# A change to a kernel

A Trainium2 kernel in raw Bass. Each change is traced through the code before it is run; then its result is given, and at the end why.

## The inputs

From the reference program:

~~~python
kernel_name = 'mk_gnn_resnorm_d4_gnn_r16_5b4d64'
~~~

The reference program's inputs, by name, type and shape:

~~~text
x: float32 [3125, 256]
src: int32 [100000]
dst: int32 [100000]
edge_attr_4: float32 [100000, 4]
edge_attr_8: float32 [100000, 8]
edge_weight: float32 [100000]
node_vec: float32 [3125]
L0_gnn_Wq: float32 [256, 256]
L0_gnn_bq: float32 [256]
L0_gnn_Wk: float32 [256, 256]
L0_gnn_bk: float32 [256]
L0_gnn_Wv: float32 [256, 256]
L0_gnn_bv: float32 [256]
L0_gnn_Wt: float32 [2, 8]
L0_gnn_bt: float32 [8]
L0_gnn_Wo: float32 [256, 256]
L0_gnn_bo: float32 [256]
L1_gnn_w1_s: float32 [64, 64]
L1_gnn_w1_v: float32 [64, 64]
L1_gnn_wsc_s: float32 [64, 64]
L1_gnn_wsc_v: float32 [64, 64]
L1_gnn_w2_s: float32 [128, 64]
L1_gnn_w2_v: float32 [128, 64]
L1_gnn_fc_w1: float32 [8, 64]
L1_gnn_fc_w2: float32 [64, 64]
L1_gnn_fc_w3: float32 [64, 256]
L1_gnn_g_s: float32 [64]
L1_gnn_g_v: float32 [64]
L2_gnn_Wq: float32 [256, 256]
L2_gnn_bq: float32 [256]
L2_gnn_Wk: float32 [256, 256]
L2_gnn_bk: float32 [256]
L2_gnn_Wv: float32 [256, 256]
L2_gnn_bv: float32 [256]
L2_gnn_Wo: float32 [256, 256]
L2_gnn_bo: float32 [256]
L3_gnn_W1: float32 [256, 256]
L3_gnn_b1: float32 [256]
L3_gnn_W2: float32 [256, 256]
L3_gnn_b2: float32 [256]
~~~

## The kernel

This version passes the check below. Parts that the changes do not touch are left out, as marked.

~~~python
from contextlib import ExitStack
import numpy as np
import concourse.bass as bass
from concourse import mybir
F32 = mybir.dt.float32
I32 = mybir.dt.int32
BF16 = mybir.dt.bfloat16
ALU = mybir.AluOpType
ACT = mybir.ActivationFunctionType
AX = mybir.AxisListType
P = 128
N_NODES = 3125
N_EDGES = 100000
D = 256
H = 8
DH = D // H
HC = DH + 1
AC = H * HC
# ... lines 19 to 23 left out
NB = NT + 1
PAD_KEY = NB * P - 1
Q = 4
ME = Q * P
NM = (E_PAD + NB * (ME - 1)) // ME
U = 4
NM += -NM % U
NMA = NM + 6
NEG = -1.0e30
LN_EPS = 1e-5
CREDIT = U
class Macro:
    def __init__(self, i, off, before=0, per=U):
        self.i, self.off, self.before, self.per = i, off, before, per
        self.u, self.v = off % per, off % 2
    def done(self, lag=0):
        return self.i * self.per + (self.off + 1 + CREDIT - lag + self.before)
    def turns(self, n, lag=0):
        return self.i * n + ((self.off // self.per + 1 - lag) * n + self.before // self.per * n)
    def index(self):
        return self.i * self.per + self.off
class Chain:
    def __init__(self, engine, sem):
        self.e, self.sem, self.n, self.i, self.per, self.at = engine, sem, 0, 0, 0, 0
    def __call__(self, ins):
        ins.then_inc(self.sem, 1)
        self.n += 1
        return self.n
    def wait(self, n=None):
        self.e.wait_ge(self.sem, self.i * self.per + (self.n if n is None else n))
    def enter(self, i, per):
        self.i, self.per, self.at = i, per, self.n
    def leave(self, times):
        assert self.n - self.at == self.per, (self.n - self.at, self.per)
        self.n = self.at + self.per * times
        self.i = self.per = 0
def top(ap):
    return ap.bitcast(BF16)[..., 1::2]
def bcast(ap, axis, shape):
    return ap.unsqueeze(axis).to_broadcast(shape)
def gnn_kernel(nc, io, out):
    ctx = ExitStack()
    with ctx:
        def sb(name, shape, dt=F32):
            return ctx.enter_context(nc.sbuf_tensor(name, shape, dt))
        def sem(name):
            return ctx.enter_context(nc.semaphore(name))
        def dram(name, shape, dt=F32):
            return nc.dram_tensor(name, shape, dt, kind="Internal").ap()
        WD, WS = 3, 16
        TT = NMA * Q
        recs = {"d": dram("rec_d", [P * TT, WD]), "s": dram("rec_s", [P * TT, WS])}
        kv0 = dram("kv0", [NB * P, 2 * D])
        y1 = dram("y1", [NB * P, D])
        kv2 = dram("kv2", [NB * P, 2 * D])
        x3 = dram("x3", [NB * P, D])
        iota = sb("iota", [P, P])
        iota26 = sb("iota26", [P, NB])
        pcol = sb("pcol", [P, 1])
        ident = sb("ident", [P, P])
        ones = sb("ones", [P, P])
        x_sb = sb("x_sb", [P, NB, D])
        qz = sb("qz", [P, NB, D])
        acc_raw = sb("acc", [P, NB, AC + D])
        qp = acc_raw[:, :, AC:AC + D].bitcast(BF16)
        m_run = sb("m_run", [P, NB, H])
        jmap = {"d": sb("jmap_d", [1, NMA], I32), "s": sb("jmap_s", [1, NMA], I32)}
        deg = sb("deg", [P, NB])
        rec = {"d": sb("rec_sb_d", [P, U, Q, WD + 1]), "s": sb("rec_sb_s", [P, U, Q, WS])}
        all_d = sb("all_d", [P, TT, WD])
        gat = sb("gat", [P, U, Q, 2 * D])
        oh = sb("oh", [P, U, Q, P])
        big = sb("big", [P, 4 * Q * D])
        work = sb("work", [P, 2432])
        tri = work[:, 0:P]
        small = sb("small", [P, 640])
        wts = sb("wts", [P, 3 * 2 * D])
        rows = sb("rows", [P, 3 * D])
        by_src = sb("by_src", [P, 3, EC + EC // (NM // U)])
        ps = ctx.enter_context(nc.psum_tensor("ps", [P, 8, 512], F32))
        sems = {}
        credits = []
        def S(name):
            if name not in sems:
                sems[name] = sem(name)
            return sems[name]
        T = nc.tensor
        V = nc.vector
        A = nc.scalar
        G = nc.gpsimd
        s_bar = sem("s_bar")
        the_vchain = Chain(None, S("c_vector"))
        def vchain(e):
            the_vchain.e = e
            return the_vchain
        bars = [0]
        programs = {k: [] for k in ("sync", "gpsimd", "scalar", "vector", "tensor")}
        def phase(**fns):
            bars[0] += 1
            meet = 5 * bars[0]
            for name, todo in programs.items():
                todo.append((fns.get(name), meet))
        ai = acc_raw[:, :, :].rearrange("p a b -> p (a b)")
        FREE = {"at": 0}
# ... lines 128 to 153 left out
        RH = 8
# ... lines 155 to 201 left out
        phase(sync=consts_sync, vector=consts_vector, gpsimd=consts_gpsimd)
# ... lines 203 to 293 left out
                def turn(i, at_i):
                    for h in range(2):
                        if at_i is not None:
                            e.wait_ge(slot_of[h], at_i * (16 * RH) + 16 * RH)
                        at = i * (2 * RH) + h * RH
                        for w, col in parts:
                            o = rr[:, h, :, w]
                            if w == 0:
                                o = o.bitcast(I32)
                            A.activation(o, col[:, bass.ds(at, RH)], ACT.Copy).then_inc(S("s_ring_d"), 1)
                        A.activation(pring[:, h * RH:(h + 1) * RH], pos_i[:, bass.ds(at, RH)], ACT.Copy)\
                            .then_inc(S("s_ring_d"), 1)
# ... lines 306 to 313 left out
                        e.sem_inc(S("s_gp"), 1)
# ... lines 315 to 352 left out
                e.sem_inc(S("s_gp"), 1)
# ... lines 354 to 368 left out
        phase(sync=load, vector=place, tensor=totals)
        fill_ring, scatter = write_by_dst()
        load, place, totals = sort("s")
        phase(sync=load, vector=place, tensor=totals, scalar=fill_ring, gpsimd=scatter)
# ... lines 373 to 375 left out
        def stages(tag, *names, credit=CREDIT):
            made = {}
            for n in names:
                made[n] = sem(f"{tag}_{n}")
                credits.append((made[n], credit))
            return made
# ... lines 382 to 389 left out
        def project(tag, n_chunks, zin, loads, groups, evac, out_dma=None, prepare=None, prep_ws=None):
# ... lines 391 to 398 left out
            def load(e):
                for dst_ap, src_ap in loads:
                    e.dma_start(dst_ap, src_ap).then_inc(s_w, 16)
                if out_dma is not None:
                    with e.Fori(0, NB // 2) as i:
                        for u in range(2):
                            m = Macro(i, u, before, 2)
                            at = e.snap(m.index())
# ... lines 407 to 418 left out
            def tensor(e):
                e.wait_ge(s_w, loaded)
                e.wait_ge(s_ready, ready)
                with e.Fori(0, NB // 2) as i:
                    for u in range(2):
# ... lines 424 to 426 left out
                        for c in range(n_chunks):
                            last = T.transpose(ps[:, u, c * P:(c + 1) * P], xs[:, u, c * P:(c + 1) * P],
# ... lines 429 to 432 left out
                        for b, c0, c1, terms in groups:
                            for n, (c, w) in enumerate(terms):
                                last = T.matmul(ps[:, 2 + 2 * u + b, c0:c1], xt[:, u, c * P:(c + 1) * P], w,
                                                start=(n == 0), stop=(n == len(terms) - 1))
                        last.then_inc(s["mm"], 1)
            def scalar(e):
                with e.Fori(0, NB // 2) as i:
                    for u in range(2):
                        m = Macro(i, u, before, 2)
                        e.wait_ge(s["turn"], m.done())
                        e.wait_ge(s["mm"], m.done(2))
                        A.activation(xt[:, u, 0:wide], ps[:, u, 0:wide], ACT.Copy).then_inc(s["xt"], 1)
            def vector(e):
                c = vchain(e)
                if prepare:
                    prepare(e, c)
                e.wait_ge(s_w, loaded)
                if prep_ws:
                    prep_ws(e, c)
                c.wait()
                e.sem_inc(s_ready, 1)
                with e.Fori(0, NB // 2) as i:
                    for u in range(2):
                        m = Macro(i, u, before, 2)
                        e.wait_ge(s["mm"], m.done())
                        if out_dma is not None:
                            e.wait_ge(s_out[u], Macro(i, u, kept, 2).turns(16, 1) + 1)
                        evac(e, m, ps[:, 2 + 2 * u:4 + 2 * u, :], stage[:, u, :]).then_inc(s["evac"], 1)
# ... lines 461 to 474 left out
        def layernorm(tag, before=None, after=None, roots=()):
# ... lines 476 to 501 left out
            def scalar(e):
                for n, t in enumerate(todo):
                    e.wait_ge(s_act[0], n + 1)
                    A.activation(t, t, ACT.Sqrt).then_inc(s_act[1], 1)
            return vector, scalar
        def macro_loops(ahead, first, body, after=None, start=0, side=None):
# ... lines 508 to 525 left out
        def attention(L, k, table):
# ... lines 527 to 529 left out
            if not timed:
                s_hm, s_hr = sem(f"a{L}_hm"), sem(f"a{L}_hr")
                credits.append((s_hr, 3))
            s_rec = [sem(f"a{L}_rec{u}") for u in range(U)]
            s_gat = [sem(f"a{L}_gat{u}") for u in range(U)]
            s_go = sem(f"a{L}_go")
            cB = sem(f"a{L}_cB")
# ... lines 537 to 539 left out
            acc = acc_raw[:, :, 0:AC]
            r_sb = rec[k]
            oht = xs
            prod = big[:, 0:Q * D].rearrange("p (q c) -> p q c", q=Q)
            pvb = big[:, Q * D:Q * D + 2 * Q * AC].rearrange("p (u q c) -> p u q c", u=2, q=Q)
            col = lambda a, n: small[:, a:a + n]
            v4 = lambda a: a.rearrange("p (q h) -> p q h", q=Q)
            td, ab, sg, ln = (col(a, 4) for a in (0, 4, 8, 12))
            sc, t1, t2, sm = (col(a, 32) for a in (32, 64, 96, 128))
            ff = [col(a, 8) for a in (184, 416)]
            mq, mn, dd, mx = (col(a, 8) for a in (160, 168, 176, 192))
# ... lines 551 to 554 left out
            s3 = small[:, 288:336].bitcast(BF16)
            st3 = small[:, 336:400].bitcast(BF16)
            nh = [work[:, c:c + 256].bitcast(BF16) for c in (2048, 1024)]
            sel = small[:, 400:416].bitcast(BF16)
            bigI = work[:, 2304:2368].bitcast(BF16)
            identb = work[:, 2368:2432].bitcast(BF16)
            w0, w1, bt4 = rows[:, 0:8], rows[:, 8:16], rows[:, 16:48]
            bank7 = ps[:, 7, :]
            psQ = [ps[:, 1 + 2 * v * timed:3 + 2 * v * timed, :].rearrange("p b c -> p (b c)")
                   for v in range(2)]
            psO = [ps[:, 5 + v if timed else 3, 0:AC] for v in range(2)]
# ... lines 566 to 568 left out
            turned = ps[:, 0, 0:Q * P // 2].bitcast(BF16)
            q_lag, o_lag = (2, 2) if timed else (1, 1)
            r = recs["s"].rearrange("(p m q) w -> m p (q w)", p=P, q=Q)
            def record(e, m):
                at = e.snap(m.index() * Q)
# ... lines 574 to 582 left out
            def sync_a(e, m):
                at = e.snap(m.index())
# ... lines 585 to 601 left out
            def pool_a(e, m):
                have_record(e, m)
                e.wait_ge(s["pv"], m.done(U))
                e.sem_inc(S("s_gp"), 1)
                for q in range(Q):
                    e.indirect_dma_start(
                        out=gat[:, m.u, q, :], out_offset=None, in_=table,
                        in_offset=bass.IndirectOffsetOnAxis(ap=r_sb[:, m.u, q, 0:1].bitcast(I32), axis=0),
                    ).then_inc(s_gat[m.u], 16)
            def pool(e):
# ... lines 612 to 614 left out
                else:
                    def turn(e, M):
                        pool_a(e, M(AHEAD))
                        e.wait_ge(s_gat[M(0).u], M(0).turns(64))
                        weight_values(e, M(0), G)
                    macro_loops(AHEAD, pool_a, turn, start=START)(e)
            def transposes(e, m):
                e.wait_ge(s["oh"], m.done())
                e.wait_ge(s["oht"], m.done(1))
                for q in range(Q):
                    last = T.transpose(turned[:, q * P:(q + 1) * P], top(oh[:, m.u, q, :]), identb)
                last.then_inc(s["tr"], 1)
            def queries(e, m, some=range(Q), j=None):
                j = bucket(e, m) if j is None else j
                if some[0] == 0:
                    e.wait_ge(s["oht"], m.done())
                    e.wait_ge(s["prod"], m.done(q_lag))
                for q in some:
                    o = top(oht[:, m.v, q * P:(q + 1) * P])
                    to = psQ[m.v][:, q * D:(q + 1) * D]
                    T.matmul(to, o, qp[:, bass.ds(j, 1), 0:D], start=True, stop=False)
                    T.matmul(to, o, qp[:, bass.ds(j, 1), D:2 * D], start=False, stop=False)
                    last = T.matmul(to, o, top(qz[:, bass.ds(j, 1), :]), start=False, stop=True)
                if some[-1] == Q - 1:
                    last.then_inc(s["qx"], 1)
            def node_times(e, m):
# ... lines 641 to 644 left out
                for q in range(Q):
                    last = T.matmul(times[:, q, :], top(oht[:, m.v, q * P:(q + 1) * P]), tp[:, bass.ds(j, 1), :],
                                    start=True, stop=True)
                last.then_inc(s["tx"], 1)
            def maxima(e, m, z=None, ahead=None):
# ... lines 650 to 656 left out
                else:
# ... lines 658 to 667 left out
                    for q in range(Q):
                        last = T.matmul(bank7[:, 152 + q * H:160 + q * H], oht[:, m.v, q * P:(q + 1) * P], mn,
                                        start=True, stop=True)
                    last.then_inc(s["me"], 1)
            def sums(e, m, some=range(Q)):
                if some[0] == 0:
                    e.wait_ge(s["p"], m.done())
                    e.wait_ge(s["pv"], m.done())
                    e.wait_ge(s["flush"], m.done(o_lag))
                for q in some:
                    last = T.matmul(psO[m.v], oh[:, m.u, q, :], pvb[:, m.v, q, :], start=(q == 0), stop=(q == Q - 1))
                if some[-1] == Q - 1:
                    last.then_inc(s["sum"], 1)
            def node_scores(h, b, v):
                for q in range(Q):
                    c = q * H + h
                    T.matmul(ps[:, b, q * P:(q + 1) * P], sel[0:96, c:c + 1].to_broadcast([96, P]),
                             st3[0:96, :], start=(q == 0), stop=False)
                T.matmul(ps[:, b, :], bigI, nh[v], start=False, stop=True).then_inc(s_hm, 1)
            def tensor(e):
# ... lines 688 to 704 left out
                def turn(e, M):
                    if timed:
                        maxima(e, M(1), M(0))
                        sums(e, M(0), range(2, 3))
                        transposes(e, M(3))
                        sums(e, M(0), range(3, Q))
                        node_times(e, M(3))
                        queries(e, M(3))
                    else:
                        maxima(e, M(1), ahead=M(2))
                        transposes(e, M(3))
                        sums(e, M(0))
# ... lines 717 to 729 left out
            def act(e, m):
# ... lines 731 to 735 left out
                A.activation(pvb[:, m.v, :, :].rearrange("p q (h c) -> p q h c", c=HC)[:, :, :, DH],
                             v4(sm), ACT.Exp).then_inc(s["p"], 1)
                A.activation(ff[m.v], dd, ACT.Exp).then_inc(s["ef"], 1)
            def scalar(e):
                e.wait_ge(s_go, 1)
# ... lines 741 to 755 left out
                def turn(e, M):
                    if timed:
                        preload(e, M(1))
                        evac(e, M(3))
                        act(e, M(1))
                        record(e, M(1 + U))
                        log_times(e, M(2))
                    else:
                        act(e, M(1))
                        evac(e, M(3))
                macro_loops(0, None, turn, start=START, side=side.get("scalar"))(e)
            def one_hot(e, m, q):
                if q == 0:
                    have_record(e, m)
                    e.wait_ge(s["sum"], m.done(U))
                ins = V.tensor_scalar(oh[:, m.u, q, :], iota[:, :], r_sb[:, m.u, q, 1:2], None, ALU.is_equal)
                if q == Q - 1:
                    ins.then_inc(s["oh"], 1)
            def bucket(e, m):
                return e.value_load(jmap[k][0:1, bass.ds(m.index(), 1)], min_val=0, max_val=NB - 1)
# ... lines 776 to 798 left out
            def score_timed(c, e, a, z, nxt, b, y):
                e.wait_ge(s["qx"], a.done())
# ... lines 801 to 804 left out
                e.wait_ge(s["prod"], a.done())
# ... lines 806 to 817 left out
                V.tensor_reduce(mq, sc.rearrange("p (q h) -> p h q", q=Q), AX.X, ALU.max).then_inc(s["mq"], 1)
                if y:
                    add_sums(c, e, y, jy, k_fl)
                ja = bucket(e, a)
# ... lines 822 to 828 left out
                V.tensor_scalar(dg, ident[0:H, 0:H], mr, None, ALU.mult).then_inc(s["dg"], 1)
# ... lines 830 to 832 left out
                mj = m_run[:, bass.ds(ja, 1), :]
# ... lines 834 to 838 left out
                k_dd = c(V.tensor_tensor(dd, mj, mn, ALU.subtract))
                next(more)
                c.wait(k_dd)
                V.tensor_scalar(mj, mn, 1.0, None, ALU.mult).then_inc(s["f"], 1)
                next(more)
            def score_plain(c, e, a, _z, nxt, _b, y):
                e.wait_ge(s["qx"], a.done())
                multiply(e, a)
                jy = bucket(e, y) if y else None
                e.wait_ge(s["prod"], a.done())
# ... lines 849 to 860 left out
                V.tensor_tensor(s3[:, 64:96], r1, s3[:, 32:64], ALU.subtract).then_inc(s["s3"], 1)
                ja = bucket(e, a)
                if y:
                    k_fl = rescale(c, e, y, jy)
                for h in range(H):
                    e.wait_ge(s_hm, a.i * (U * H) + (a.off * H + h + 1))
                    V.tensor_reduce(mx[:, h:h + 1], ps[:, 4 + h % 3, :], AX.X, ALU.max)\
                        .then_inc(s_hr, 1)
                mj = m_run[:, bass.ds(ja, 1), :]
                e.wait_ge(s_hr, a.i * (U * H) + (a.off * H + H + 3))
                V.tensor_tensor(mn, mj, mx, ALU.max).then_inc(s["mq"], 1)
                if y:
                    add_sums(c, e, y, jy, k_fl)
                e.wait_ge(s["mq"], a.done())
                k_dd = c(V.tensor_tensor(dd, mj, mn, ALU.subtract))
                e.wait_ge(s["me"], a.done())
                c(V.tensor_tensor(v4(sm), v4(sc), v4(bank7[:, 152:184]), ALU.subtract))
                c.wait(k_dd)
                V.tensor_scalar(mj, mn, 1.0, None, ALU.mult).then_inc(s["f"], 1)
            def multiply(e, m):
                e.wait_ge(s_gat[m.u], m.turns(64))
                V.tensor_tensor(prod, psQ[m.v].rearrange("p (q c) -> p q c", q=Q), gat[:, m.u, :, 0:D],
                                ALU.mult).then_inc(s["prod"], 1)
            def weight_values(e, m, engine=V):
                e.wait_ge(s["p"], m.done())
                pw = pvb[:, m.v, :, :].rearrange("p q (h c) -> p q h c", c=HC)
                gv = gat[:, m.u, :, D:2 * D].rearrange("p q (h c) -> p q h c", c=DH)
                engine.tensor_tensor(pw[:, :, :, 0:DH], gv, pw[:, :, :, DH:HC].to_broadcast([P, Q, H, DH]),
                                ALU.mult).then_inc(s["pv"], 1)
            def rescale(c, e, m, j):
                aj = acc[:, bass.ds(j, 1), :].rearrange("p a (h c) -> p (a h) c", c=HC)
                e.wait_ge(s["ef"], m.done())
                e.wait_ge(s["flush"], m.done(1))
                return c(V.tensor_tensor(aj, aj, bcast(ff[m.v], 2, [P, H, HC]), ALU.mult))
            def add_sums(c, e, m, j, k_fl):
                aj = acc[:, bass.ds(j, 1), :].rearrange("p a (h c) -> p (a h) c", c=HC)
                c.wait(k_fl)
                e.wait_ge(s["sum"], m.done())
                V.tensor_tensor(aj, aj, psO[m.v].rearrange("p (h c) -> p h c", c=HC), ALU.add).then_inc(s["flush"], 1)
            def dve(e):
# ... lines 901 to 911 left out
                if timed:
                    e.sem_inc(S("c_nv"), 1)
                    c(V.memset(wts[:, :], 0.0))
                    e.wait_ge(S("s_wt"), 16 * 8)
                    left = small[:, 0:NB]
                    c(V.tensor_copy(tp[:, :, 0], deg[:, :]))
                    c.wait()
                    c(V.tensor_tensor(left, deg[:, :], tp[:, :, 0], ALU.subtract))
                    c.wait()
                    c(V.tensor_copy(tp[:, :, 1], left))
                    c.wait()
                    c(V.tensor_tensor(tp[:, :, 2], left, tp[:, :, 1], ALU.subtract))
                else:
                    c(V.tensor_scalar(bigI, ident[:, :], NEG, None, ALU.mult))
                    for b in range(3):
                        c(V.tensor_copy(sel[32 * b:32 * b + 32, :], ident[32 * b:32 * b + 32, 32 * b:32 * b + 32]))
                c.wait()
                e.sem_inc(s_go, 1)
                score = score_timed if timed else score_plain
                cc = Chain(e, cB)
                for m in range(AHEAD - 1):
                    for q in range(Q):
                        one_hot(e, Macro(0, m), q)
                if timed:
                    for _ in times_1(cc, e, Macro(0, 0)):
                        pass
                score(cc, e, Macro(0, 0), None, Macro(0, AHEAD - 1), Macro(0, 1), None)
                if START:
                    score(cc, e, Macro(0, 1), Macro(0, 0), Macro(0, 3), Macro(0, 2), None)
                first = cc.n
                per = cc_per[L]
                def turn(e, M):
                    c = Chain(e, cB)
                    z = M(START)
                    c.n = first + (z.off - START) * per
                    c.enter(z.i, U * per)
                    score(c, e, M(1 + START), z, M(AHEAD + START), M(2 + START), M(START - 1))
                    assert c.n - c.at == per, (L, c.n - c.at)
# ... lines 950 to 955 stand in the diff
        def qkv(tag, L, table):
            loads = []
            for n, x in enumerate("qkv"):
                loads.append((wk[:, :, n * D:(n + 1) * D], halves(io[f"L{L}_gnn_W{x}"])))
                loads.append((rows[:, n * D:(n + 1) * D], row_bcast(io[f"L{L}_gnn_b{x}"])))
            groups = [(0, 0, D, [(c, wk[:, c, 0:D]) for c in range(2)]),
                      (1, 0, 2 * D, [(c, wk[:, c, D:3 * D]) for c in range(2)])]
            def evac(e, m, pp, st):
                V.tensor_tensor(qz[:, bass.ds(m.index(), 1), :], pp[:, 0, 0:D], rows[:, 0:D], ALU.add)
                return V.tensor_tensor(st, pp[:, 1, :], rows[:, D:3 * D], ALU.add)
            project(tag, 2, x_sb, loads, groups, evac, store_rows(table, 2 * D))
        def add_to_x(e, m, pp, st):
            xj = x_sb[:, bass.ds(m.index(), 1), :]
            return V.tensor_tensor(xj, xj, pp[:, 0, 0:D], ALU.add)
        def out_proj(tag, L, prepare=None):
            def prep(e, c):
                if prepare:
                    prepare(e, c)
            def bias(e, c):
                c(V.tensor_tensor(x_sb[:, :, :], x_sb[:, :, :], bcast(rows[:, 0:D], 1, [P, NB, D]), ALU.add))
            loads = [(wk[:, :, 0:D], halves(io[f"L{L}_gnn_Wo"])), (rows[:, 0:D], row_bcast(io[f"L{L}_gnn_bo"]))]
            project(tag, 2, qz, loads, [(0, 0, D, [(c, wk[:, c, 0:D]) for c in range(2)])], add_to_x,
                    prepare=prep, prep_ws=bias)
        acc4 = acc_raw[:, :, 0:AC].rearrange("p j (h c) -> p j h c", c=HC)
        qz4 = qz[:, :, :].rearrange("p j (h c) -> p j h c", c=DH)
        def softmax_over_edges():
            gmax = small[:, 0:H]
            F = big[:, 0:NT * H]
            Fv = F.rearrange("p (j h) -> p j h", h=H)
            den = big[:, NT * H:2 * NT * H].rearrange("p (j h) -> p j h", h=H)
            part = small[:, 8:16]
            rz = small[:, 16:24]
            def vector(e):
                c = vchain(e)
                c(V.tensor_reduce(gmax, m_run[:, 0:NT, :].rearrange("p j h -> p h j"), AX.X, ALU.max))
                c.wait()
                V.tensor_tensor(Fv, m_run[:, 0:NT, :], bcast(gmax, 1, [P, NT, H]), ALU.subtract).then_inc(S("n0_f"), 1)
# ... lines 993 to 995 left out
                V.tensor_reduce(part, den.rearrange("p j h -> p h j"), AX.X, ALU.add).then_inc(S("n0_f"), 1)
# ... lines 997 to 1006 left out
            def scalar(e):
                e.wait_ge(S("n0_f"), 1)
                A.activation(F, F, ACT.Exp).then_inc(S("n0_e"), 1)
            def tensor(e):
                e.wait_ge(S("n0_f"), 2)
                T.matmul(ps[:, 7, 0:H], ones[:, :], part, start=True, stop=True).then_inc(S("n0_z"), 1)
# ... lines 1013 to 1018 left out
        phase(vector=v_ln, scalar=a_ln)
        INV_SQRT3 = 3.0 ** -0.5
        y_scale = MUL ** -0.5
        def layer1():
# ... lines 1023 to 1025 left out
            w_zero = sem("p1_zero")
# ... lines 1027 to 1044 left out
            def clear(e):
                V.memset(wts[:, 0:4 * P], 0.0).then_inc(w_zero, 1)
# ... lines 1047 to 1050 left out
            s_rec = [sem(f"e1_rec{u}") for u in range(U)]
            s_gat = [sem(f"e1_gat{u}") for u in range(U)]
            cB = sem("e1_cB")
            r_sb = rec["s"]
# ... lines 1055 to 1057 left out
            at = work[0:8, 0:512]
# ... lines 1059 to 1070 left out
            acc = acc_raw[:, :, 0:2 * D]
            def sync_a(e, m):
                i = e.snap(m.index())
                e.wait_ge(s["msg"], m.done(U))
                r = recs["s"].rearrange("(p m q) w -> m p (q w)", p=P, q=Q)
                e.dma_start(r_sb[:, m.u, :, :].rearrange("p q w -> p (q w)"),
                            r[bass.ds(i, 1)].rearrange("a p c -> p (a c)")).then_inc(s_rec[m.u], 16)
# ... lines 1078 to 1081 left out
            def pool_a(e, m):
                e.wait_ge(s_rec[m.u], m.turns(16))
                e.wait_ge(s["msg"], m.done(U))
                e.sem_inc(S("s_gp"), 1)
                for q in range(Q):
                    e.indirect_dma_start(
                        out=rows_y[m.u][:, q, :], out_offset=None, in_=y1,
                        in_offset=bass.IndirectOffsetOnAxis(ap=r_sb[:, m.u, q, 0:1].bitcast(I32), axis=0),
                    ).then_inc(s_gat[m.u], 16)
            def transposes(e, m):
                e.wait_ge(s_rec[m.u], m.turns(16))
                e.wait_ge(s["g2"], m.done(1))
                for q in range(Q):
                    last = T.transpose(ps[0:8, 0, q * P:(q + 1) * P], r_sb[:, m.u, q, 6:14], ident[:, :])
                last.then_inc(s["tr"], 1)
            def layer_1(e, m):
                e.wait_ge(s["at"], m.done())
                e.wait_ge(s["g1"], m.done(1))
                T.matmul(ps[0:64, 1, :], fc1, at, start=True, stop=True).then_inc(s["h1"], 1)
            def layer_2(e, m):
                e.wait_ge(s["g1"], m.done())
                e.wait_ge(s["g2"], m.done(1))
                e.sem_inc(S("s_pe"), 1)
                T.matmul(ps[0:64, 0, :], fc2, h1, start=True, stop=True).then_inc(s["h2"], 1)
            def layer_3(e, m):
                e.wait_ge(s["g2"], m.done())
                e.wait_ge(s["wr"], m.done(1))
                for q in range(Q):
                    last = T.matmul(psW[:, q].rearrange("p k n -> p (k n)"), h2[:, q * P:(q + 1) * P], fc3,
                                    start=True, stop=True)
                last.then_inc(s["w"], 1)
            def sums(e, m, q):
                if q == 0:
                    e.wait_ge(s["oh"], m.done())
                    e.wait_ge(s["msg"], m.done())
                    e.wait_ge(s["flush"], m.done(2))
                T.matmul(psDeg[m.v], top(oh[:, m.u, q, :]), top(ones[:, 0:1]), start=(q == 0), stop=(q == Q - 1))
                ins = T.matmul(ps[:, 5 + m.v, :], oh[:, m.u, q, :],
                               msg[m.v][:, q].rearrange("p c h n -> p (c h n)"),
                               start=(q == 0), stop=(q == Q - 1))
                if q == Q - 1:
                    ins.then_inc(s["sum"], 1)
            def tensor(e):
                e.wait_ge(S("e1_fc"), 48)
                e.wait_ge(S("e1_go"), 1)
                for m in range(2):
                    for part in (transposes, layer_1, layer_2, layer_3):
                        part(e, Macro(0, m))
                def turn(e, M):
                    transposes(e, M(2))
                    sums(e, M(0), 0)
                    layer_1(e, M(2))
                    sums(e, M(0), 1)
                    layer_2(e, M(2))
                    sums(e, M(0), 2)
                    sums(e, M(0), 3)
                    layer_3(e, M(2))
                macro_loops(0, None, turn)(e)
            def act(e, m):
                e.wait_ge(s["tr"], m.done())
                e.wait_ge(s["h1"], m.done(1))
                A.activation(at, ps[0:8, 0, :], ACT.Copy).then_inc(s["at"], 1)
                e.wait_ge(s["h1"], m.done())
                e.wait_ge(s["h2"], m.done(1))
                A.activation(h1, ps[0:64, 1, :], ACT.Silu, scale=8.0 ** -0.5).then_inc(s["g1"], 1)
                e.wait_ge(s["h2"], m.done())
                e.wait_ge(s["w"], m.done(1))
                A.activation(h2, ps[0:64, 0, :], ACT.Silu, scale=MUL ** -0.5).then_inc(s["g2"], 1)
                e.wait_ge(s["w"], m.done())
                e.wait_ge(s["wr"], m.done(1))
                for q in range(Q):
                    last = A.activation(wac[:, q], psW[:, q, 0:3:2, :], ACT.Copy, scale=r_sb[:, m.u, q, 2:3])
                last.then_inc(s["wac"], 1)
            def one_hot(e, m, q):
                if q == 0:
                    e.wait_ge(s_rec[m.u], m.turns(16))
                    e.wait_ge(s["sum"], m.done(U))
                ins = V.tensor_scalar(oh[:, m.u, q, :], iota[:, :], r_sb[:, m.u, q, 1:2], None, ALU.is_equal)
                if q == Q - 1:
                    ins.then_inc(s["oh"], 1)
            def messages(c, e, m, nxt):
# ... lines 1163 to 1167 left out
                e.wait_ge(s_gat[m.u], m.turns(64))
# ... lines 1169 to 1177 left out
                e.wait_ge(s["sum"], m.done(2))
# ... lines 1179 to 1188 left out
            def add_sums(c, e, m):
                j = e.value_load(jmap["s"][0:1, bass.ds(m.index(), 1)], min_val=0, max_val=NB - 1)
                e.wait_ge(s["flush"], m.done(1))
                e.wait_ge(s["sum"], m.done())
                dj, aj = deg[:, bass.ds(j, 1)], acc[:, bass.ds(j, 1), :]
                V.tensor_tensor(dj, dj, psDeg[m.v], ALU.add)
                V.tensor_tensor(aj, aj, ps[:, 5 + m.v, :], ALU.add).then_inc(s["flush"], 1)
            def dve(e):
# ... lines 1197 to 1200 left out
                e.sem_inc(S("e1_go"), 1)
# ... lines 1202 to 1204 left out
                cc = Chain(e, cB)
                messages(cc, e, Macro(0, 0), Macro(0, 2))
                per = cc.n
                def turn(e, M):
                    c = Chain(e, cB)
                    c.n = per * M(1).off
                    c.enter(M(1).i, U * per)
                    messages(c, e, M(1), M(3))
                    assert c.n - c.at == per
                    add_sums(c, e, M(0))
# ... lines 1215 to 1218 left out
            s_act = (sem("o1_go"), sem("o1_root"))
            def scale(e):
# ... lines 1221 to 1223 left out
                e.sem_inc(s_act[0], 1)
# ... lines 1225 to 1229 left out
            def root(e):
                e.wait_ge(s_act[0], 1)
                A.activation(deg[:, :], deg[:, :], ACT.Sqrt).then_inc(s_act[1], 1)
# ... lines 1233 to 1244 left out
            def rms(e, c, s_act):
# ... lines 1246 to 1250 left out
                c(V.tensor_reduce(st_[:, NB:2 * NB], sq[:, :, MUL:D], AX.X, ALU.add))
                c.wait()
                c(V.tensor_scalar(st_[:, NB:2 * NB], st_[:, NB:2 * NB], 1.0 / 3.0, None, ALU.mult))
                c.wait()
                rstd(e, c, s_act, 1, st_, 1.0 / MUL, tmp_)
                zs = qz[:, :, 0:MUL]
                zv = qz[:, :, MUL:D]
                c(V.tensor_tensor(zs, zs, bcast(st_[:, 0:NB], 2, [P, NB, MUL]), ALU.mult))
                c(V.tensor_tensor(zv, zv, bcast(st_[:, NB:2 * NB], 2, [P, NB, 3 * MUL]), ALU.mult))
                c.wait()
                c(V.tensor_tensor(zs, zs, bcast(rows[:, 0:MUL], 1, [P, NB, MUL]), ALU.mult))
                for d in range(3):
                    zd = qz[:, :, (d + 1) * MUL:(d + 2) * MUL]
                    c(V.tensor_tensor(zd, zd, bcast(rows[:, MUL:2 * MUL], 1, [P, NB, MUL]), ALU.mult))
                c.wait()
                xs_ = x_sb[:, :, 0:MUL]
                c(V.tensor_tensor(xs_, xs_, zs, ALU.add))
                for d in range(3):
                    xd = x_sb[:, :, MUL + d::3]
                    c(V.tensor_tensor(xd, xd, qz[:, :, (d + 1) * MUL:(d + 2) * MUL], ALU.add))
                c.wait()
                return 1
            v1_, a1_ = layernorm("l1", before=rms, roots=[small[:, 192:192 + 2 * NB]])
            phase(vector=v1_, scalar=a1_)
        layer1()
        def softmax_by_node(e, c):
            den = acc4[:, :, :, DH]
            c(V.tensor_scalar(den, den, 1e-30, None, ALU.max))
            c.wait()
            c(V.reciprocal(big[:, 0:NB * H].rearrange("p (j h) -> p j h", h=H), den))
            c.wait()
            rden = big[:, 0:NB * H].rearrange("p (j h) -> p j h", h=H)
            for h in range(H):
                c(V.tensor_tensor(qz4[:, :, h, :], acc4[:, :, h, 0:DH], bcast(rden[:, :, h], 2, [P, NB, DH]),
                                  ALU.mult))
# ... lines 1286 to 1292 stand in the diff
        def layer3():
            s = stages("e3", "rec", "oh", "sum", "flush")
            s_gat = [sem(f"e3_gat{u}") for u in range(U)]
            r_sb = rec["d"]
            acc = acc_raw[:, :, 0:D]
            def record(e, m):
                at = e.snap(m.index() * Q)
                e.wait_ge(s["sum"], m.done(U))
                A.activation(r_sb[:, m.u, :, 0:WD], all_d[:, bass.ds(at, Q), :], ACT.Copy).then_inc(s["rec"], 1)
            def sync(e):
                e.dma_start(x3.rearrange("(j p) c -> p j c", p=P), x_sb[:, :, :]).then_inc(S("e3_x"), 16)
                e.wait_ge(S("e3_x"), 16)
            def pool_a(e, m):
                e.wait_ge(s["rec"], m.done())
                e.wait_ge(s["sum"], m.done(U))
                e.sem_inc(S("s_gp"), 1)
                for q in range(Q):
                    e.indirect_dma_start(
                        out=gat[:, m.u, q, 0:D], out_offset=None, in_=x3,
                        in_offset=bass.IndirectOffsetOnAxis(ap=r_sb[:, m.u, q, 0:1].bitcast(I32), axis=0),
                    ).then_inc(s_gat[m.u], 16)
            def pool(e):
                e.wait_ge(S("e3_x"), 16)
                macro_loops(3, pool_a, lambda e, M: pool_a(e, M(3)))(e)
            def pe(e, m):
                e.wait_ge(s["oh"], m.done())
                e.wait_ge(s_gat[m.u], m.turns(64))
                e.wait_ge(s["flush"], m.done(2))
                for q in range(Q):
                    last = T.matmul(ps[:, 5 + m.v, 0:D], oh[:, m.u, q, :], gat[:, m.u, q, 0:D],
                                    start=(q == 0), stop=(q == Q - 1))
                last.then_inc(s["sum"], 1)
            def tensor(e):
                macro_loops(0, None, lambda e, M: pe(e, M(0)))(e)
            def dve_a(e, m):
                e.wait_ge(s["rec"], m.done())
                e.wait_ge(s["sum"], m.done(U))
                for q in range(Q):
                    last = V.tensor_scalar(oh[:, m.u, q, :], iota[:, :], r_sb[:, m.u, q, 1:2],
                                           r_sb[:, m.u, q, 2:3], ALU.is_equal, ALU.mult)
                last.then_inc(s["oh"], 1)
            def dve_b(e, m):
                j = e.value_load(jmap["d"][0:1, bass.ds(m.index(), 1)], min_val=0, max_val=NB - 1)
                e.wait_ge(s["flush"], m.done(1))
                e.wait_ge(s["sum"], m.done())
                aj = acc[:, bass.ds(j, 1), :]
                V.tensor_tensor(aj, aj, ps[:, 5 + m.v, 0:D], ALU.add).then_inc(s["flush"], 1)
            def dve(e):
                V.memset(acc, 0.0).then_inc(S("e3_z"), 1)
# ... lines 1342 to 1354 left out
            def bias(e, c):
# ... lines 1356 to 1362 left out
            def normalize(e, c, s_act):
# ... lines 1364 to 1371 left out
                e.sem_inc(s_act[0], 1)
# ... lines 1373 to 1400 left out
        def _(e):
            for counter, start in credits:
                e.sem_inc(counter, start)
# ... lines 1404 to 1449 left out
~~~

## The check

Each version is built for the chip and then run in the instruction-level simulator with its race detector on. The run must end, and the outputs must be finite and agree with the reference within bounds. A version can fail by a data race, a semaphore race, a deadlock, NaN or inf, wrong values, a read of memory that it has not written, or a refusal by the build. The simulator fills memory that was never written with NaN and refuses most reads of bytes that still belong to an earlier tile.

## Change 1, to the kernel above

~~~diff
--- before.py
+++ after.py
@@ -950,6 +950,261 @@
                 macro_loops(0, None, turn)(e)
             phase(sync=sync, gpsimd=pool, scalar=scalar, tensor=tensor, vector=dve)
         cc_per = {0: 16, 2: 7}
+        def attention_by_node(table):
+            s = stages("a2", "oh", "tr", "oht", "qx", "prod", "s3", "st", "sp", "mq", "me", "f", "ef", "p",
+                       "pv", "sum", "rs", "flush")
+            s_hm, s_hr = sem("a2_hm"), sem("a2_hr")
+            credits.append((s_hr, 3))
+            s_rec = [sem(f"a2_rec{u}") for u in range(U)]
+            s_gat = [sem(f"a2_gat{u}") for u in range(U)]
+            s_go = sem("a2_go")
+            cB = sem("a2_cB")
+            PAIRS = H // 2
+            acc = acc_raw[:, :, 0:AC]
+            r_sb = rec["s"]
+            oht = [work[:, u * 512:(u + 1) * 512] for u in range(U)]
+            nh = [wts[:, u * 256:(u + 1) * 256].bitcast(BF16) for u in range(U)]
+            st3 = [wts[0:24, 1024 + v * 256:1280 + v * 256].bitcast(BF16) for v in range(2)]
+            prod = big[:, 0:Q * D].rearrange("p (q c) -> p q c", q=Q)
+            pvb = big[:, Q * D:Q * D + 2 * Q * AC].rearrange("p (u q c) -> p u q c", u=2, q=Q)
+            away = big[:, 3136:3648].rearrange("p (q n) -> p q n", q=Q)
+            col = lambda a, n: small[:, a:a + n]
+            v4 = lambda a: a.rearrange("p (q h) -> p q h", q=Q)
+            s3 = [col(v * 96, 96).rearrange("p (q k h) -> p q k h", q=Q, k=3) for v in range(2)]
+            sm = col(192, 32)
+            mn, dd, mx = col(224, 8), col(232, 8), col(240, 8)
+            ff = [col(248 + 8 * v, 8) for v in range(2)]
+            sel = col(264, 4).bitcast(BF16)
+            sel_f = col(272, 8)
+            bigI = work[:, 2304:2368].bitcast(BF16)
+            identb = work[:, 2368:2432].bitcast(BF16)
+            turned = ps[:, 0, 0:256].bitcast(BF16)
+            scores = ps[0:24, 0, 256:512].bitcast(BF16)
+            psQ = ps[:, 1:3, :].rearrange("p b c -> p (b c)")
+            psH = [ps[:, 3 + 2 * v:5 + 2 * v, :] for v in range(2)]
+            psO = ps[:, 7, 0:AC]
+            at_edge = ps[:, 7, 288:288 + Q * H]
+            r = recs["s"].rearrange("(p m q) w -> m p (q w)", p=P, q=Q)
+            def load_record(e, m):
+                at = e.snap(m.index())
+                e.wait_ge(s["prod"], m.done(U))
+                e.dma_start(r_sb[:, m.u, :, :].rearrange("p q w -> p (q w)"),
+                            r[bass.ds(at, 1)].rearrange("a p c -> p (a c)")).then_inc(s_rec[m.u], 16)
+            sync = macro_loops(U, load_record, lambda e, M: load_record(e, M(U)), start=1)
+            def gather(e, m):
+                e.wait_ge(s_rec[m.u], m.turns(16))
+                e.wait_ge(s["pv"], m.done(U))
+                e.sem_inc(S("s_gp"), 1)
+                for q in range(Q):
+                    e.indirect_dma_start(
+                        out=gat[:, m.u, q, :], out_offset=None, in_=table,
+                        in_offset=bass.IndirectOffsetOnAxis(ap=r_sb[:, m.u, q, 0:1].bitcast(I32), axis=0),
+                    ).then_inc(s_gat[m.u], 16)
+            def weight_values(e, m):
+                e.wait_ge(s_gat[m.u], m.turns(64))
+                e.wait_ge(s["p"], m.done())
+                pw = pvb[:, m.v, :, :].rearrange("p q (h c) -> p q h c", c=HC)
+                gv = gat[:, m.u, :, D:2 * D].rearrange("p q (h c) -> p q h c", c=DH)
+                G.tensor_tensor(pw[:, :, :, 0:DH], gv, pw[:, :, :, DH:HC].to_broadcast([P, Q, H, DH]),
+                                ALU.mult).then_inc(s["pv"], 1)
+            def pool_turn(e, M):
+                weight_values(e, M(0))
+                gather(e, M(U))
+            pool = macro_loops(U, gather, pool_turn, start=1)
+            def bucket(e, m):
+                return e.value_load(jmap["s"][0:1, bass.ds(m.index(), 1)], min_val=0, max_val=NB - 1)
+            def turn_one_hots(e, m):
+                e.wait_ge(s["oh"], m.done())
+                e.wait_ge(s["oht"], m.done(1))
+                for q in range(Q):
+                    last = T.transpose(turned[:, q * P:(q + 1) * P], top(oh[:, m.u, q, :]), identb)
+                last.then_inc(s["tr"], 1)
+            def queries(e, m):
+                j = bucket(e, m)
+                e.wait_ge(s["oht"], m.done())
+                e.wait_ge(s["prod"], m.done(1))
+                for q in range(Q):
+                    o = top(oht[m.u][:, q * P:(q + 1) * P])
+                    to = psQ[:, q * D:(q + 1) * D]
+                    T.matmul(to, o, qp[:, bass.ds(j, 1), 0:D], start=True, stop=False)
+                    T.matmul(to, o, qp[:, bass.ds(j, 1), D:2 * D], start=False, stop=False)
+                    last = T.matmul(to, o, top(qz[:, bass.ds(j, 1), :]), start=False, stop=True)
+                last.then_inc(s["qx"], 1)
+            def turn_scores(e, m):
+                e.wait_ge(s["s3"], m.done())
+                e.wait_ge(s["sp"], m.done(1))
+                for q in range(Q):
+                    last = T.transpose(scores[:, q * P:(q + 1) * P],
+                                       top(s3[m.v][:, q].rearrange("p k h -> p (k h)")), identb)
+                last.then_inc(s["st"], 1)
+            def node_scores(e, m, pair):
+                if pair == 0:
+                    e.wait_ge(s["sp"], m.done())
+                e.wait_ge(s_hr, m.i * (U * PAIRS) + (m.off * PAIRS + pair + 2))
+                to = psH[pair % 2]
+                for n in range(2):
+                    T.matmul(to[:, n, :], bigI, nh[m.u], start=True, stop=False)
+                for n in range(2):
+                    h = 2 * pair + n
+                    last = T.matmul(to[:, n, :], sel[0:24, h:h + 1].to_broadcast([24, P]), st3[m.v],
+                                    start=False, stop=True)
+                last.then_inc(s_hm, 1)
+            def maxima_at_edges(e, m):
+                e.wait_ge(s["mq"], m.done())
+                for q in range(Q):
+                    last = T.matmul(at_edge[:, q * H:(q + 1) * H], oht[m.u][:, q * P:(q + 1) * P], mn,
+                                    start=True, stop=True)
+                last.then_inc(s["me"], 1)
+            def sums(e, m, some):
+                if some[0] == 0:
+                    e.wait_ge(s["pv"], m.done())
+                    e.wait_ge(s["flush"], m.done(1))
+                for q in some:
+                    last = T.matmul(psO, oh[:, m.u, q, :], pvb[:, m.v, q, :], start=(q == 0), stop=(q == Q - 1))
+                if some[-1] == Q - 1:
+                    last.then_inc(s["sum"], 1)
+            def tensor_turn(e, M, start=False):
+                a, z = M(0), M(-1)
+                node_scores(e, a, 2)
+                if not start:
+                    sums(e, z, range(2))
+                node_scores(e, a, 3)
+                if not start:
+                    sums(e, z, range(2, Q))
+                maxima_at_edges(e, a)
+                node_scores(e, M(1), 0)
+                node_scores(e, M(1), 1)
+                turn_one_hots(e, M(3))
+                turn_scores(e, M(2))
+                queries(e, M(3))
+            def tensor(e):
+                m = [Macro(0, n) for n in range(3)]
+                e.wait_ge(s_go, 1)
+                turn_one_hots(e, m[0])
+                queries(e, m[0])
+                turn_one_hots(e, m[1])
+                turn_scores(e, m[0])
+                queries(e, m[1])
+                turn_one_hots(e, m[2])
+                turn_scores(e, m[1])
+                queries(e, m[2])
+                node_scores(e, m[0], 0)
+                node_scores(e, m[0], 1)
+                tensor_turn(e, lambda lag: Macro(0, lag), start=True)
+                macro_loops(0, None, lambda e, M: tensor_turn(e, lambda lag: M(1 + lag)))(e)
+            def one_hots(e, m):
+                e.wait_ge(s_rec[m.u], m.turns(16))
+                e.wait_ge(s["sum"], m.done(U))
+                for q in range(Q):
+                    A.activation(away[:, q, :], iota[:, :], ACT.Abs, scale=-1.0, bias=r_sb[:, m.u, q, 1:2])
+                A.activation(oh[:, m.u, :, :], away, ACT.Relu, scale=-1.0, bias=1.0).then_inc(s["oh"], 1)
+            def keep_one_hots(e, m):
+                e.wait_ge(s["tr"], m.done())
+                A.activation(nh[m.u], turned, ACT.Identity, scale=-1.0, bias=1.0)
+                A.activation(oht[m.u], turned, ACT.Copy).then_inc(s["oht"], 1)
+            def keep_scores(e, m):
+                e.wait_ge(s["st"], m.done())
+                A.activation(st3[m.v], scores, ACT.Copy).then_inc(s["sp"], 1)
+            def exponents(e, m):
+                e.wait_ge(s["f"], m.done())
+                e.wait_ge(s["sum"], m.done(2))
+                A.activation(pvb[:, m.v, :, :].rearrange("p q (h c) -> p q h c", c=HC)[:, :, :, DH],
+                             v4(sm), ACT.Exp).then_inc(s["p"], 1)
+                A.activation(ff[m.v], dd, ACT.Exp).then_inc(s["ef"], 1)
+            def scalar_turn(e, M):
+                one_hots(e, M(3))
+                exponents(e, M(0))
+                keep_one_hots(e, M(3))
+                keep_scores(e, M(2))
+            def scalar(e):
+                m = [Macro(0, n) for n in range(3)]
+                e.wait_ge(s_go, 1)
+                one_hots(e, m[0])
+                keep_one_hots(e, m[0])
+                one_hots(e, m[1])
+                keep_one_hots(e, m[1])
+                keep_scores(e, m[0])
+                one_hots(e, m[2])
+                keep_one_hots(e, m[2])
+                keep_scores(e, m[1])
+                macro_loops(0, None, scalar_turn, start=1)(e)
+            def multiply(e, m):
+                e.wait_ge(s_gat[m.u], m.turns(64))
+                e.wait_ge(s["qx"], m.done())
+                V.tensor_tensor(prod, psQ.rearrange("p (q c) -> p q c", q=Q), gat[:, m.u, :, 0:D],
+                                ALU.mult).then_inc(s["prod"], 1)
+            def split_scores(c, e, m):
+                t = s3[m.v]
+                e.wait_ge(s["prod"], m.done())
+                k = c(V.tensor_reduce(t[:, :, 0, :], prod.rearrange("p q (h c) -> p q h c", c=DH), AX.X, ALU.add))
+                c.wait(k)
+                k = c(V.tensor_tensor(t[:, :, 1, :], t[:, :, 0, :], top(t[:, :, 0, :]), ALU.subtract))
+                c.wait(k)
+                V.tensor_tensor(t[:, :, 2, :], t[:, :, 1, :], top(t[:, :, 1, :]), ALU.subtract).then_inc(s["s3"], 1)
+            def by_head(j):
+                return acc[:, bass.ds(j, 1), :].rearrange("p a (h c) -> p (a h) c", c=HC)
+            def rescale(e, m, j):
+                e.wait_ge(s["ef"], m.done())
+                e.wait_ge(s["flush"], m.done(1))
+                V.tensor_tensor(by_head(j), by_head(j), bcast(ff[m.v], 2, [P, H, HC]), ALU.mult)\
+                    .then_inc(s["rs"], 1)
+            def add_sums(e, m, j):
+                e.wait_ge(s["rs"], m.done())
+                e.wait_ge(s["sum"], m.done())
+                V.tensor_tensor(by_head(j), by_head(j), psO.rearrange("p (h c) -> p h c", c=HC), ALU.add)\
+                    .then_inc(s["flush"], 1)
+            def vector_turn(c, e, M, start=False):
+                a, z = M(0), M(-1)
+                ja = bucket(e, a)
+                jz = None if start else bucket(e, z)
+                mj = m_run[:, bass.ds(ja, 1), :]
+                for pair in range(PAIRS):
+                    e.wait_ge(s_hm, a.i * (U * PAIRS) + (a.off * PAIRS + pair + 1))
+                    V.tensor_reduce(mx[:, 2 * pair:2 * pair + 2], psH[pair % 2], AX.X, ALU.max).then_inc(s_hr, 1)
+                e.wait_ge(s_hr, a.i * (U * PAIRS) + (a.off * PAIRS + PAIRS + 3))
+                V.tensor_tensor(mn, mj, mx, ALU.max).then_inc(s["mq"], 1)
+                multiply(e, M(2))
+                e.wait_ge(s["mq"], a.done())
+                k_dd = c(V.tensor_tensor(dd, mj, mn, ALU.subtract))
+                e.wait_ge(s["me"], a.done())
+                c(V.tensor_tensor(v4(sm), s3[a.v][:, :, 0, :], v4(at_edge), ALU.subtract))
+                c.wait(k_dd)
+                V.tensor_scalar(mj, mn, 1.0, None, ALU.mult).then_inc(s["f"], 1)
+                split_scores(c, e, M(2))
+                if not start:
+                    add_sums(e, z, jz)
+                rescale(e, a, ja)
+            def vector(e):
+                c = vchain(e)
+                c(V.memset(acc, 0.0))
+                c(V.memset(m_run[:, :, :], NEG))
+                c(V.tensor_copy(identb, ident[:, :]))
+                c(V.tensor_scalar(bigI, ident[:, :], NEG, None, ALU.mult))
+                c(V.tensor_tensor(sel_f[0:24, :], ident[0:24, 0:8], ident[0:24, 8:16], ALU.add))
+                c(V.tensor_scalar(qz[:, :, :], qz[:, :, :], DH ** -0.5, None, ALU.mult))
+                c.wait()
+                c(V.tensor_tensor(sel[0:24, :], sel_f[0:24, :], ident[0:24, 16:24], ALU.add))
+                for part in range(2):
+                    c.wait()
+                    c(V.tensor_copy(qp[:, :, part * D:(part + 1) * D], qz[:, :, :]))
+                    c.wait()
+                    c(V.tensor_tensor(qz[:, :, :], qz[:, :, :], qp[:, :, part * D:(part + 1) * D], ALU.subtract))
+                c.wait()
+                e.sem_inc(s_go, 1)
+                cc = Chain(e, cB)
+                for n in range(2):
+                    multiply(e, Macro(0, n))
+                    split_scores(cc, e, Macro(0, n))
+                vector_turn(cc, e, lambda lag: Macro(0, lag), start=True)
+                first, per = cc.n, 4
+                def turn(e, M):
+                    c = Chain(e, cB)
+                    c.n = first + M(0).off * per
+                    c.enter(M(0).i, U * per)
+                    vector_turn(c, e, lambda lag: M(1 + lag))
+                    assert c.n - c.at == per
+                macro_loops(0, None, turn)(e)
+            phase(sync=sync, gpsimd=pool, scalar=scalar, tensor=tensor, vector=vector)
         wk = wts[:, :].rearrange("p (c n) -> p c n", c=2)
         def halves(w):
             return w.rearrange("(c p) n -> p c n", p=P)
@@ -1286,7 +1541,7 @@
             c.wait()
         def layer2():
             qkv("p2", 2, kv2)
-            attention(2, "s", kv2)
+            attention_by_node(kv2)
             out_proj("o2", 2, prepare=softmax_by_node)
             v, a = layernorm("l2")
             phase(vector=v, scalar=a)
~~~

### Trace

1. The diff by hunk.
- New `attention_by_node(table)`: stage semaphores `a2_*` with credit 4, `s_hm`, and `s_hr` with credit 3.
- Its SBUF views: `oht` and `nh` have four slots each in `work` and `wts`. `st3` is in `wts`, `prod`, `pvb` and `away` are in `big`, and `s3`, `sm`, `mn`, `dd`, `mx`, `ff` and `sel` are in `small`.
- Its PSUM: bank 0 holds `turned` (words 0:256) and `scores` (words 256:512, partitions 0:24). Banks 1-2 hold `psQ`, banks 3-6 `psH`, bank 7 `psO` and `at_edge`.
- Programs: sync loads records. Pool gathers and weights values. PE runs `tensor_turn`, ACT builds the one-hots and copies, and DVE runs `vector_turn`.
- `layer2` now calls `attention_by_node(kv2)`.

2. Space. `pvb` covers 1024 to 1024 + 2·4·264 = 3136, and `away` covers 3136:3648 of `big`'s 4096. `oht` ends at 2048 of `work`, with `bigI` at 2304 and `identb` at 2368:2432. `nh` takes 0:1024 of `wts` and `st3` ends at 1536, exactly its width. In `small`, `s3` ends at 192, then come `sm` 192:224, `mn`, `dd`, `mx` up to 248, `ff` up to 264, `sel` 264:268 and `sel_f` 272:280. Nothing overlaps.

3. Do the head-pair counts close? Let k = 4·index + pair. PE waits for `s_hr` ≥ k+2. With credit 3 that is k−1 completed reductions, so pair k−2, the last user of `psH[pair % 2]`, has been read. DVE waits for 4·index+7 before reading `mx`: 3 + 4(index+1), meaning all four reductions. For macro 0 that is 7, for macro 5 (i=1, off=1) it is 16+4+7 = 27, and three plus 24 reductions is 27. These counts agree.

4. Is the DVE chain count right? The two prologue `split_scores` calls add 2 each. The starting `vector_turn` adds `dd`, `sm` and two splits, 4 in all. So `first` = 8 and `per` = 4. In the loop `c.enter(M(0).i, U * per)` gives 16 per trip, and the assertion sees 4. The body of `macro_loops` is left out, so its final trip cannot be traced; `NMA = NM + 6` leaves room for the lookahead of 4 or 5.

5. Does `mn = max(mj, mx)` read a stale `mj` when two macros share a bucket? The writer increments `s["f"]`. ACT waits for it before `ef`, and `rescale` of the earlier macro waits for `ef` on DVE before the next turn begins. That chain orders it. The same `ef` wait protects the rewrites of `dd`, `sm` and `mn`, with `me` covering PE's read of `mn`.

6. Bank 7: PE writes `psO` for z, then `at_edge` for a. DVE reads both only after `me(a)`. The next PE write there, `sums(a)`, waits for `pv(a)` (hence `f(a)`, issued after the `sm` read) and for `flush(z)`. That bank is kept apart.

7. Now ACT's `one_hots`, first call `one_hots(e, m[0])`. Four instructions write
`A.activation(away[:, q, :], iota[:, :], ACT.Abs, scale=-1.0, bias=r_sb[:, m.u, q, 1:2])`
and none of them increments anything. The next ACT instruction is
`A.activation(oh[:, m.u, :, :], away, ACT.Relu, scale=-1.0, bias=1.0).then_inc(s["oh"], 1)`,
which reads all 512 columns of `away`. Is there a wait between them? The two `wait_ge` calls stand before the loop over q, on `s_rec` and `s["sum"]`; nothing stands after it. The slice q=3, columns 384:512, is written by the instruction directly in front of the reader.

8. Could ACT's strict FIFO close this? FIFO orders starts. The Trainium skill's Vector engine page warns that a same-engine read-after-write without a semaphore reads stale data, names a ScalarE accumulator output used as the next op's `scale`, and says that AWS's compiler wants a semaphore there. The printed DVE code follows that rule: `split_scores` puts `c.wait(k)` between dependent ops, and `rescale`/`add_sums` pass through `s["rs"]`. ACT has no counterpart for `away`. So this read-after-write is unordered, in the first macro and in every later one, whatever the schedule.

9. Bank 0. PE issues `turn_one_hots(M(3))`, increments `tr`, then issues `turn_scores(M(2))`, writing `ps[0:24, 0, 256:512]`. ACT, after `tr(M3)`, reads `turned` = `ps[:, 0, 0:256]` twice in `keep_one_hots(M(3))`. Does PE wait for `oht(M3)` before writing? `turn_scores` waits for `s["s3"]` of M2 and `s["sp"]` with `done(1)`, i.e. M1. The wait for `oht(M3)` comes only in `queries(M(3))`, afterwards.

10. Does `s3(M2)` imply that ACT has finished? DVE makes it after `f(a)`, and ACT starts its exponents at that same `f(a)`. DVE then needs a 1024-element reduction and two small ops, while ACT needs two small exponents and two 512-column copies. Neither waits for the other, so their ends can overlap. The bytes are disjoint, but bank and quadrant 0 are common. The PSUM page of the Trainium skill calls a PE write against a ScalarE read there a collision. This is a second fault of the same class.

11. Remaining places. `sel` has ones at k mod 8 = h, matching `(k h)`, and three truncated bf16 parts carry the score. The mask adds −1e30 first and the score last, so matching edges get 0 + score. `queries` waits for `prod` of the previous macro before rewriting `psQ`. `load_record` waits for `prod` with `done(U)`, behind both readers of the record. `st3[m.v]` is rewritten only after PE has passed the earlier `node_scores`. Arithmetic and counts give no earlier fault. The float bias 1.0 on ACT depends on the builder, and no printed line refuses it.

12. Weighing. The build and the counters look sound. The first fault met is ACT's `away` write followed directly by its read, present on every schedule from macro 0 of layer 2. The bank 0 overlap between `turn_scores` and `keep_one_hots` comes after it. Both are accesses that nothing orders, so a data race is forecast, with stale values only as its consequence.

Verdict before the run: it fails with a data race (chance of passing: 4 in 100).

### Result

The version failed with a data race.

~~~text
RaceCondition: Single-core race (core 0)
READ(big) without proper synchronization with prior op WRITE(big) which is Activation instruction #4046, but this READ is only synchronized with Activation instructions through #4045.
Prior Instruction I-2020 : ACT Activation wait:S[a2_sum]>=1 out=[dt.float32@big_set+3136:[[4096, 128], [1, 128]]] in=[dt.float32@iota_set:[[128, 128], [1, 128]], dt.float32@rec_sb_s_set+1:[[256, 128], [1, 1]], -1, 0] func=ActivationFunctionType.Abs 
Current Instruction I-2024 : ACT Activation out=[dt.float32@oh_set:[[2048, 128], [1, 512]]] in=[dt.float32@big_set+3136:[[4096, 128], [1, 512]], 1, -1, 0] func=ActivationFunctionType.Relu  update:S[a2_oh]++1
~~~

## Trying a fix

Steps 7 and 8 found it: `I-2020` (#4046) is the q=0 Abs write, `I-2024` the Relu reading `big` at 3136. ACT needs its own counted wait. Mended too: step 9's bank 0 overlap, its prologue mirror, and `split_scores` overwriting `s3[a.v]` without awaiting the `sm` read.

~~~diff
--- before.py
+++ after.py
@@ -952,5 +952,5 @@
         cc_per = {0: 16, 2: 7}
         def attention_by_node(table):
-            s = stages("a2", "oh", "tr", "oht", "qx", "prod", "s3", "st", "sp", "mq", "me", "f", "ef", "p",
+            s = stages("a2", "away", "oh", "tr", "oht", "qx", "prod", "s3", "st", "sp", "mq", "me", "f", "ef", "p",
                        "pv", "sum", "rs", "flush")
             s_hm, s_hr = sem("a2_hm"), sem("a2_hr")
@@ -1015,4 +1015,5 @@
                 return e.value_load(jmap["s"][0:1, bass.ds(m.index(), 1)], min_val=0, max_val=NB - 1)
             def turn_one_hots(e, m):
+                e.wait_ge(s["sp"], m.done(2))
                 e.wait_ge(s["oh"], m.done())
                 e.wait_ge(s["oht"], m.done(1))
@@ -1032,4 +1033,5 @@
                 last.then_inc(s["qx"], 1)
             def turn_scores(e, m):
+                e.wait_ge(s["oht"], m.done(-1))
                 e.wait_ge(s["s3"], m.done())
                 e.wait_ge(s["sp"], m.done(1))
@@ -1097,5 +1099,7 @@
                 e.wait_ge(s["sum"], m.done(U))
                 for q in range(Q):
-                    A.activation(away[:, q, :], iota[:, :], ACT.Abs, scale=-1.0, bias=r_sb[:, m.u, q, 1:2])
+                    last = A.activation(away[:, q, :], iota[:, :], ACT.Abs, scale=-1.0, bias=r_sb[:, m.u, q, 1:2])
+                last.then_inc(s["away"], 1)
+                e.wait_ge(s["away"], m.done())
                 A.activation(oh[:, m.u, :, :], away, ACT.Relu, scale=-1.0, bias=1.0).then_inc(s["oh"], 1)
             def keep_one_hots(e, m):
@@ -1169,5 +1173,5 @@
                 e.wait_ge(s["me"], a.done())
                 c(V.tensor_tensor(v4(sm), s3[a.v][:, :, 0, :], v4(at_edge), ALU.subtract))
-                c.wait(k_dd)
+                c.wait()
                 V.tensor_scalar(mj, mn, 1.0, None, ALU.mult).then_inc(s["f"], 1)
                 split_scores(c, e, M(2))
~~~

The last Abs increments `away` and Relu waits for that count, so all four slices have landed. The next Abs writes follow `tr`, hence the finished Relu. The bank 0 waits ask only for ACT work that needs no later PE step, so no cycle forms, and the chain still counts 4. The risk is one more semaphore, left-out loop ends, and a fault hidden behind this early stop. Chance of passing: 77 in 100.

The patched version passed the check.

The pass confirms that the counted wait on `away` cures the reported race; the patched version was not run on a chip. The bank 0 waits and the wider `c.wait()` were not tested alone, so they are not proven. The wait in `turn_scores` gives up the overlap of its transposes with `keep_one_hots`. The new wait in `turn_one_hots` adds no order. In the loop it repeats that of `node_scores`. In the prologue ACT issues `keep_scores(e, m[0])` before `one_hots(e, m[2])`, so the wait for `oh` of macro 2 already covers it. The "prologue mirror" that the try set out to mend was therefore no fault.

## Why change 1 failed

The message gives the rule: a read needs synchronization with the write even on its own engine. Before the change `one_hot` wrote `oh` from `iota` in one DVE instruction for each q, with no scratch to reread.

Harm on a chip is unclear. The Trainium skill's Vector engine page measured stale reads in other forms, which one intervening DVE op removed. Here the Relu reaches the q=3 slice only after 384 columns.

The trace in hindsight. The forecast was right. Step 7 decided it, and step 8 gave the reason. Step 7 stressed the q=3 slice; the message names q=0, and the missing wait covers both. Step 4 left the last trip of `macro_loops` open because its body is not printed. The doubt in step 11 about the float bias is settled: the Relu was built with it.

The second fault, steps 9 and 10 on bank 0, is not shown by either run. Step 9 looked at the steady loop; the same pair also stands unordered in the prologue, as `turn_scores(e, m[0])` against `keep_one_hots(e, m[1])`. The new wait in `turn_scores` orders both. The trace also did not ask about `s3`, whose slot `split_scores` rewrites on DVE after the `sm` read; no run reported it.

To carry over. When a change adds a two-step computation on ScalarE or VectorE through a scratch buffer, check that a wait on that engine before the read covers the completion of the last write, by that write's own increment or by one ordered after it, or that an explicit drain of that engine stands between the two.
